# A change to a kernel

A Trainium2 kernel in raw Bass. Each change is traced through the code before it is run; then its result is given, and at the end why.

## The inputs

From the reference program:

~~~python
kernel_name = 'mk_adj_preln_d4_adj_r2_318d94'
~~~

The reference program's inputs, by name, type and shape:

~~~text
x: float32 [2048, 128]
adj: float32 [2048, 2048]
L1_gnn_W: float32 [128, 256]
L1_gnn_b: float32 [128]
L2_gnn_conv_w: float32 [7, 128, 128]
L2_gnn_conv_b: float32 [7, 128]
L2_gnn_pool_w: float32 [3, 128]
L2_gnn_bn_g: float32 [7, 128]
L2_gnn_bn_b: float32 [7, 128]
L3_gnn_weight: float32 [256, 128]
~~~

## The kernel

This version passes the check below. Parts that the changes do not touch are left out, as marked.

~~~python
import concourse.bass as bass
from concourse import mybir
from contextlib import ExitStack
F32 = mybir.dt.float32
F16 = mybir.dt.float16
BF16 = mybir.dt.bfloat16
I32 = mybir.dt.int32
U32 = mybir.dt.uint32
ALU = mybir.AluOpType
ACT = mybir.ActivationFunctionType
AX = mybir.AxisListType
P = 128
N0 = 2048
NL = [N0 >> l for l in range(4)]
TL = [n // P for n in NL]
QL = [max(1, n // 512) for n in NL]
CW = [min(512, n) for n in NL]
S = 2048.0
SY = 16.0
LN_EPS = 1e-5
BN_EPS = 1e-5
CLAMP = 9.0109139
GL = [0, 1, 2, 3, 2, 1, 0]
SPLIT = (1, 3)
RANKS_BEFORE = {3: 2, 4: 1, 5: 0}
class Banks:
    def __init__(self, full, free):
        self.full, self.free = full, free
        self.count = [0] * 8
        self.at = {}
        self.turn = {"aux": 0}
    def plan(self, stage, n, banks=None, first=0):
        for i in range(first, first + n):
            b = banks[i % len(banks)] if banks else 4 + self.turn["aux"] % 4
            if not banks:
                self.turn["aux"] += 1
            self.at[(stage, i)] = (b, self.count[b])
            self.count[b] += 1
    def bank(self, stage, i=0):
        return self.at[(stage, i)][0]
    def wait_free(self, pe, stage, i=0):
        b, nth = self.at[(stage, i)]
        if nth:
            pe.wait_ge(self.free[b], nth)
    def filled(self, ins, stage, i=0):
        ins.then_inc(self.full[self.at[(stage, i)][0]], 1)
    def wait_full(self, eng, stage, i=0):
        b, nth = self.at[(stage, i)]
        eng.wait_ge(self.full[b], nth + 1)
    def read(self, ins, stage, i=0):
        ins.then_inc(self.free[self.at[(stage, i)][0]], 1)
    def wait_read(self, eng, stage, i=0):
        b, nth = self.at[(stage, i)]
        eng.wait_ge(self.free[b], nth + 1)
class Steps:
    def __init__(self, eng, sem):
        self.eng, self.sem, self.n = eng, sem, 0
    def did(self, ins):
        ins.then_inc(self.sem, 1)
        self.n += 1
    def settle(self):
        self.eng.wait_ge(self.sem, self.n)
def graph_stack_kernel(nc, x, adj, sage_w, sage_b, conv_w, conv_b, pool_w, bn_g, bn_b, cat_w, out):
    ctx = ExitStack()
    with ctx:
        def sb(name, shape, dt=F32):
            return ctx.enter_context(nc.sbuf_tensor(name, shape, dt))
        sems = {}
        def sem(name):
            if name not in sems:
                sems[name] = ctx.enter_context(nc.semaphore(name))
            return sems[name]
        atp_dram = [nc.dram_tensor(f"adjT_part{j}", [N0, N0], F16).ap() for j in range(2)]
        a_dram = {l: nc.dram_tensor(f"a{l}_rows", [NL[l], NL[l]], F32).ap() for l in (1, 2)}
        at_dram = {l: nc.dram_tensor(f"a{l}T_rows", [NL[l], NL[l]], F32).ap() for l in (1, 2)}
        pay_dram = [nc.dram_tensor(f"features{l}", [NL[l], P], F32).ap() for l in range(3)]
        ps = ctx.enter_context(nc.psum_tensor("ps", [P, 8, 512], F32))
# ... lines 78 to 151 left out
        def lsel(l):
            return view(big, 64, [TL[l], NL[l + 1]]), view(big, 80, [TL[l], NL[l + 1]])
# ... lines 154 to 184 left out
        permf = sb("permf", [P, 8])
        full = [sem(f"bank{b}_full") for b in range(8)]
        free = [sem(f"bank{b}_free") for b in range(8)]
        bk = Banks(full, free)
        def between(g, n):
            return {1: {0: [("dnrow", 0)], 2: [("dnrow", 1)],
                        **{3 + i: [("nat", i // 2, i % 2)] for i in range(12)}},
                    2: {0: [("dnrow", 0), ("nat", 0, 0)], **{rt: [("nat", rt, 0)] for rt in range(1, 4)}},
                    3: {0: [("dnrow", 0), ("rankrow", 0)]},
                    4: {0: [("rankrow", 0)], 1: [("rankrow", 1)]},
                    5: {2 * q: [("rankrow", q)] for q in range(4)}}[g].get(n, [])
        def nat_in_pooling(l, t):
            return [(6 + t // 2, t % 2)] if l == 1 and t < 4 else []
        accs = [0, 1, 2, 3]
        bk.plan("setup", 1)
        bk.plan("pnorm", 1)
        bk.plan("msg", 4, accs)
        bk.plan("adjT", 64)
        bk.plan("csum0", 1)
        bk.plan("msg_nat", 1)
        bk.plan("csum1", 1)
        bk.plan("msg_nat", 3, first=1)
        bk.plan("prod1", 4, accs)
        for q, stage in enumerate(["dnrow0", "dnrow0", "hT1", "hT1", "dnrow0", "dnrow0", "hT1", "hT1"]):
            bk.plan(stage, 1, first=(0, 1, 0, 1, 2, 3, 2, 3)[q])
        bk.plan("out1", 4)
        def plan_gcn(g):
            q = QL[GL[g]]
            for c in range(q):
                if g == 0:
                    bk.plan("hT2", 1, [bk.bank("out1", 0)], first=c)
                    bk.plan("y0", 1, [bk.bank("out1", 1 + c % 2)], first=c)
                else:
                    bk.plan(f"y{g}", 1, first=c)
            if g in (1, 2, 3):
                bk.plan(f"rowsum{g}", 1)
            bk.plan(f"conv{g}", q, accs)
            if g == 6:
                bk.plan("dnrow0b", 4)
            elif g:
                for n in range(q * TL[GL[g]]):
                    for kind, *i in between(g, n):
                        if kind == "nat":
                            bk.plan(f"nat{GL[g]}_{i[0]}_{i[1]}", 1)
                        else:
                            bk.plan(f"dnrow{g}" if kind == "dnrow" else f"rankrow{RANKS_BEFORE[g]}", 1, first=i[0])
        def plan_pool(l):
            bk.plan(f"score{l}", QL[l], accs)
# ... lines 233 to 288 left out
 "cmp_used": [(l, TL[l] - 1) for l in levels],
# ... lines 290 to 303 left out
        def at(name, stage, n):
            before = 0
            for s, total in signals[name]:
                if s == stage:
                    return sem(name), before + n
                before += total
            raise KeyError((name, stage))
        def aux(stage, i=0):
            return ps[:, bk.bank(stage, i), :]
        def xin_of(g):
            return {0: hT, 1: feat1, 2: feat2, 3: feat3, 4: xin, 5: xin, 6: hT}[g]
        def z_of(g):
            return zT0 if GL[g] == 0 else zTs
        def bn_out(g):
            return {0: res[0], 1: res[1], 2: res[2], 3: zTs, 4: zTs, 5: zTs, 6: zT0}[g]
        def scratch(l):
            if l == 0:
                return srow0, cmp0, pay0, xs0
            return srow_s, cmp_s, pay_s, xs_s
        def blk(t):
            return slice((t % 4) * P, (t % 4 + 1) * P)
        def chunk_tiles(l, q):
            return range(4 * q, min(4 * q + 4, TL[l]))
        def normed(eng, s, c):
            if s:
                eng.wait_ge(*at("ln_h", s, 2 * c + 2))
            eng.wait_ge(*at("ln_h_act", s, 2 * c + 2 if s else 4 * c + 4))
        def ring_row_in(eng, it):
            eng.wait_ge(sem(f"row_in{it % 4}"), 16 * (it // 4 + 1))
        def sel_read(eng, l, c):
            if l == 1:
                bk.wait_read(eng, f"sel0_{c}_0")
                bk.wait_read(eng, f"sel0_{c}_1")
            else:
                bk.wait_read(eng, f"sel{l - 1}_{c}")
        def cmps(l, t):
            return 2 * (t + 1) - (1 if t == TL[l] - 1 else 0)
# ... lines 341 to 370 left out
            def pay_out(l):
                for q in range(QL[l]):
                    bk.wait_read(sp, f"pay{l}", q)
                sp.dma_start(pay_dram[l].rearrange("(t p) d -> p t d", p=P), scratch(l)[2][:, 0:TL[l], :])\
                    .then_inc(sem("pay_out"), 16)
# ... lines 376 to 385 left out
            def at_lo_in(jt):
                sp.dma_start(at_lo[:, jt:jt + 4, :],
                             atp_dram[1][jt * P:(jt + 4) * P, :].rearrange("(t p) k -> p t k", p=P))\
                    .then_inc(sem("at_lo_back"), 16)
# ... lines 390 to 448 left out
            def gather(dst, src, index, done):
                nc.gpsimd.indirect_dma_start(
                    out=dst, out_offset=None, in_=src,
                    in_offset=bass.IndirectOffsetOnAxis(index, 0)).then_inc(done, 16)
            def gather_features(l):
                pool.wait_ge(*at("pay_out", l, 16))
                for t in range(TL[l + 1]):
                    gather(scratch(l)[3][:, t, :], pay_dram[l], perm[l][:, t:t + 1].bitcast(U32), sem("xs_in"))
            def unit_diag(l, c):
                sel_read(pool, l, c)
                b = aT[l][:, c, c * P:(c + 1) * P]
                nc.gpsimd.affine_select(out=b, in_=b, compare_op=ALU.not_equal, fill=1.0,
                                        base=0, pattern=[[-1, P]], channel_multiplier=1)\
                    .then_inc(sem("unit"), 1)
# ... lines 463 to 467 left out
            def p0(c):
                return perm[0][:, c:c + 1].bitcast(U32)
            def gather_l0(rt):
                if rt >= 3:
                    bk.wait_full(pool, f"selL0_{rt - 3}", 3)
                gather(g_ring[rt % 3], adj, p0(rt), sem(f"g_in{rt % 3}"))
            def gather_b0(c):
                if c >= 2:
                    bk.wait_full(pool, f"selB0_{c - 2}", 3)
                for j in range(2):
                    gather(b_ring[c % 2][j], atp_dram[j], p0(c), sem(f"b_in{c % 2}"))
# ... lines 479 to 511 left out
        def _(act):
            def copy_out(stage, i, dst, src, **kw):
                bk.wait_full(act, stage, i)
                bk.read(nc.scalar.activation(dst, src, ACT.Copy, **kw), stage, i)
            def layernorm(s, behind=lambda c: None):
                def std(c):
                    cs = slice(4 * c, 4 * c + 4)
                    act.wait_ge(*at("ln_mv", s, 4 * c + 4))
                    nc.scalar.activation(lnp[:, 0, cs], mv[:, cs, 1], ACT.Sqrt,
                                         bias=eps[:, 2:3] if s in SPLIT else eps[:, 0:1],
                                         scale=1.0 / (S * S) if s in SPLIT else 1.0).then_inc(sem("ln_std"), 1)
                def rest(c):
                    act.wait_ge(*at("ln_r", s, c + 1))
                    for t in range(4 * c + (2 if s else 0), 4 * c + 4):
                        nc.scalar.activation(h_nat[:, t, :], x_nat[:, t, :], ACT.Relu,
                                             bias=lnp[:, 2, t:t + 1], scale=lnp[:, 1, t:t + 1])\
                            .then_inc(sem("ln_h_act"), 1)
                    if s in SPLIT:
                        normed(act, s, c)
                        nc.scalar.activation(xh[:, 4 * c:4 * c + 4, :], h_nat[:, 4 * c:4 * c + 4, :],
                                             ACT.Relu).then_inc(sem("x_hi"), 1)
                for c in range(4):
                    std(c)
                    rest(c)
                    behind(c)
# ... lines 537 to 556 left out
            for q in range(4):
                copy_out("msg", q, zT0[:, q * 512:(q + 1) * 512], ps[:, q, :])
            def hT_out(stage, scale, chunks=range(4)):
                for q in chunks:
                    bk.wait_full(act, stage, q)
                    bk.read(nc.scalar.activation(hT[:, q * 512:(q + 1) * 512], aux(stage, q), ACT.Relu, scale=scale),
                            stage, q)
            def product_out(stage):
                for q in range(4):
                    copy_out(stage, q, zT0[:, q * 512:(q + 1) * 512], ps[:, q, :], scale=1.0 / (S * S))
            def degree_root(l):
                act.wait_ge(*at("deg", l, 2))
                nc.scalar.activation(degs[:, 1, 0:TL[l]], degs[:, 0, 0:TL[l]], ACT.Sqrt)\
                    .then_inc(sem("deg_root"), 1)
            def dn_row_out(l, stage, chunks=None):
                for q in chunks or range(QL[l]):
                    copy_out(stage, q, dn_row[l][:, q * CW[l]:(q + 1) * CW[l]], aux(stage, q)[:, 0:CW[l]],
                             scale=1.0 / (S * SY) if l == 0 else 1.0)
            def natural(l, rt, q):
                if rt >= 2 and q == 0 and l == 1:
                    act.wait_ge(*at(f"a_out_{rt % 2}", l, 16 * (rt // 2)))
                copy_out(f"nat{l}_{rt}_{q}", 0, nst[l][rt][:, q * CW[l]:(q + 1) * CW[l]],
                         aux(f"nat{l}_{rt}_{q}")[:, 0:CW[l]])
            def conv(g):
                l, w = GL[g], CW[GL[g]]
                if g in (1, 2, 3):
                    degree_root(l)
                act.wait_ge(*at("dn", l, 1))
                if l == 0:
                    act.wait_ge(sem("dny"), 1)
                for q in range(QL[l]) if g else []:
                    bk.wait_full(act, f"y{g}", q)
                    ts = chunk_tiles(l, q)
                    for t in ts:
                        src = aux(f"y{g}", q)[:, blk(t)]
                        if l == 0:
                            nc.scalar.activation(xh[:, t, :], src, ACT.Copy, scale=dny[:, t:t + 1])\
                                .then_inc(sem("y_hi"), 1)
                        else:
                            ins = nc.scalar.activation(ys[:, t, :], src, ACT.Copy, scale=dn[l][:, t:t + 1])
                            if t == ts[-1]:
                                bk.read(ins, f"y{g}", q)
                if g == 6:
                    dn_row_out(0, "dnrow0b")
                for n in range(QL[l] * TL[l]) if l else []:
                    for kind, *i in between(g, n):
                        if kind == "nat":
                            natural(l, *i)
                        elif kind == "dnrow":
                            dn_row_out(l, f"dnrow{l}", i)
                        else:
                            up, q = RANKS_BEFORE[g], i[0]
                            copy_out(f"rankrow{up}", q, rank_row[up][:, q * CW[up]:(q + 1) * CW[up]],
                                     aux(f"rankrow{up}", q)[:, 0:CW[up]])
                act.wait_ge(*at("bn_mv", g, 1))
                nc.scalar.activation(bnp[:, 2:3], bnp[:, 1:2], ACT.Sqrt, bias=eps[:, 1:2])\
                    .then_inc(sem("bn_std"), 1)
                act.wait_ge(*at("bn_par", g, 1))
                for q in range(QL[l]):
                    sl = slice(q * w, (q + 1) * w)
                    nc.scalar.activation(bn_out(g)[:, sl], z_of(g)[:, sl], ACT.Identity,
                                         bias=bnp[:, 5:6], scale=bnp[:, 4:5]).then_inc(sem("bn"), 1)
            def pooling(l):
                cmp = scratch(l)[1]
                for t in range(TL[l]):
                    if t < TL[l] - 1:
                        b = (t + 1) * P
                        act.wait_ge(*at("cmp", l, cmps(l, t)))
                        if t:
                            act.wait_ge(*at("passed", l, t))
                        nc.scalar.activation(passed_junk[l][:, 0:NL[l] - b], cmp[t % 4][:, b:NL[l]], ACT.Copy,
                                             accum_out=passed[:, t:t + 1]).then_inc(sem("passed"), 1)
                    for rt, q in nat_in_pooling(l, t):
                        natural(l, rt, q)
                bk.wait_read(act, f"scol{l}")
                nc.scalar.activation(vals[:, 0:TL[l]], scol[:, 0:TL[l]], ACT.Tanh).then_inc(sem("vals"), 1)
                act.wait_ge(*at("vals", l, 1))
                pay = scratch(l)[2]
                for q in range(QL[l]):
                    bk.wait_full(act, f"pay{l}", q)
                    ts = chunk_tiles(l, q)
                    for t in ts:
                        ins = nc.scalar.activation(pay[:, t, 0:P], aux(f"pay{l}", q)[:, blk(t)],
                                                   ACT.Copy, scale=vals[:, t:t + 1])
                        if t == ts[-1]:
                            bk.read(ins, f"pay{l}", q)
            def kept_features(l):
                dst = {0: feat1, 1: feat2, 2: feat3}[l]
                for q in range(QL[l + 1]):
                    w = CW[l + 1]
                    copy_out(f"xs{l}", q, dst[:, q * w:(q + 1) * w], aux(f"xs{l}", q)[:, 0:w])
            layernorm(1)
            degree_root(0)
            dn_row_out(0, "dnrow0", [0, 1])
            hT_out("hT1", 1.0 / S, [0, 1])
            dn_row_out(0, "dnrow0", [2, 3])
            hT_out("hT1", 1.0 / S, [2, 3])
            product_out("prod1")
            def first_y(c):
                hT_out("hT2", 1.0, [c])
                bk.wait_full(act, "y0", c)
                nc.scalar.activation(xh[:, 4 * c:4 * c + 4, :], aux("y0", c).rearrange("p (a b) -> p a b", a=4),
                                     ACT.Copy).then_inc(sem("y_hi"), 1)
            layernorm(2, first_y)
            conv(0)
            pooling(0)
            def sel_l0(rt):
                for q in range(4):
                    bk.wait_full(act, f"selL0_{rt}", q)
                    nc.scalar.activation(sel_l[0][:, 4 * q:4 * q + 4, rt * P:(rt + 1) * P],
                                         aux(f"selL0_{rt}", q).rearrange("p (a b) -> p a b", a=4), ACT.Copy, scale=S)\
                        .then_inc(sem("sel_hi"), 1)
# ... lines 669 to 676 left out
            def sel0_out(c):
                if c == 0:
                    act.wait_ge(*at("pay_out", 0, 16))
                for half in range(2):
                    copy_out(f"sel0_{c}_{half}", 0, aT[1][:, c, half * 512:(half + 1) * 512],
                             ps[:, bk.bank(f"sel0_{c}_{half}"), :], scale=1.0 / (S * S))
            for rt in range(4):
                sel_l0(rt)
# ... lines 685 to 714 left out
            for g, l in ((3, 2), (4, 1), (5, 0)):
                up_natural(l)
                conv(g + 1)
            layernorm(3)
            hT_out("hT3", 1.0 / S)
            product_out("prod3")
        @block.vector
        def _(dve):
            own = Steps(dve, sem("dve_own"))
            V = nc.vector
# ... lines 725 to 727 left out
            def layernorm(s, ready, behind=lambda c: None):
                def moments(c):
                    ready(c)
                    for t in range(4 * c, 4 * c + 4):
                        own.did(V.bn_stats(stats[:, t, :], x_nat[:, t, :]))
                    own.settle()
                    for t in range(4 * c, 4 * c + 4):
                        V.bn_aggr(mv[:, t, :], stats[:, t, :]).then_inc(sem("ln_mv"), 1)
                def rest(c):
                    cs = slice(4 * c, 4 * c + 4)
                    dve.wait_ge(*at("ln_std", s, c + 1))
                    own.did(V.reciprocal(lnp[:, 1, cs], lnp[:, 0, cs]))
                    own.settle()
                    if s == 2:
                        own.did(V.tensor_tensor(lnp[:, 1, cs], lnp[:, 1, cs], dny[:, cs], ALU.mult))
                        own.settle()
                    V.scalar_tensor_tensor(lnp[:, 2, cs], mv[:, cs, 0], -1.0, lnp[:, 1, cs], ALU.mult, ALU.mult)\
                        .then_inc(sem("ln_r"), 1)
                    if s:
                        dve.wait_ge(*at("ln_r", s, c + 1))
                        for t in (4 * c, 4 * c + 1):
                            V.tensor_scalar(h_nat[:, t, :], x_nat[:, t, :], lnp[:, 1, t:t + 1],
                                            lnp[:, 2, t:t + 1], ALU.mult, ALU.add).then_inc(sem("ln_h"), 1)
                def low(c):
                    cs = slice(4 * c, 4 * c + 4)
                    dve.wait_ge(*at("x_hi", s, c + 1))
                    V.scalar_tensor_tensor(xl[:, cs, :].rearrange("p a b -> p (a b)"),
                                           h_nat[:, cs, :].rearrange("p a b -> p (a b)"), 0.0,
                                           xh[:, cs, :].rearrange("p a b -> p (a b)"), ALU.max, ALU.subtract)\
                        .then_inc(sem("x_lo"), 1)
                for c in range(4):
                    moments(c)
                    if c and s in SPLIT:
                        low(c - 1)
                    rest(c)
                    if c:
                        behind(c - 1)
                if s in SPLIT:
                    low(3)
                behind(3)
            bk.wait_read(dve, "setup")
            own.did(V.tensor_scalar(neg_g[:, :], cols[:, 7:14], -1.0, None, ALU.mult))
            V.tensor_tensor(degs[:, 0, 0:3], cols[:, 21:24], cols[:, 21:24], ALU.mult).then_inc(sem("pool_sq"), 1)
            bk.wait_read(dve, "pnorm")
            own.did(V.reciprocal(rnorm[:, 0:3], rnorm[:, 3:6]))
            layernorm(0, lambda c: dve.wait_ge(sem("x_in"), 16))
            for it in range(16):
                for q in range(4):
                    u = 4 * it + q
                    dve.wait_ge(sem("at_hi"), u + 1)
                    dst = [a[:, 4 * q:4 * q + 4, it * P:(it + 1) * P] for a in atp]
                    bk.read(V.scalar_tensor_tensor(dst[1], aux("adjT", u).rearrange("p (a b) -> p a b", a=4), S,
                                                   dst[0], ALU.mult, ALU.subtract), "adjT", u)
                if it % 2 and it < 15:
                    V.reduce_sum(rows[:, it:it + 1], ring[it % 4], axis=AX.X).then_inc(sem("rows_dve"), 1)
            def inverse_sums(part, ts):
                stage = f"csum{part}"
                bk.wait_full(dve, stage)
                bk.read(V.tensor_copy(csum[:, 0, ts], aux(stage)[:, ts]), stage)
                bk.wait_read(dve, stage)
                own.did(V.tensor_scalar(csum[:, 1, ts], csum[:, 0, ts], 0.0, None, ALU.is_equal))
                own.settle()
                own.did(V.tensor_tensor(csum[:, 0, ts], csum[:, 0, ts], csum[:, 1, ts], ALU.add))
# ... lines 791 to 807 left out
            def degrees(l):
# ... lines 809 to 818 left out
                own.settle()
                V.tensor_scalar(degs[:, 2, 0:n], degs[:, 0, 0:n], 0.0, None, ALU.is_gt).then_inc(sem("deg"), 1)
                dve.wait_ge(*at("deg", l, 1))
                V.tensor_scalar(degs[:, 0, 0:n], degs[:, 0, 0:n], 1e-30, None, ALU.max).then_inc(sem("deg"), 1)
                dve.wait_ge(*at("deg_root", l, 1))
                own.did(V.reciprocal(degs[:, 1, 0:n], degs[:, 1, 0:n]))
# ... lines 825 to 827 left out
                if l == 0:
                    V.tensor_scalar(dny[:, :], dn[0][:, :], SY, None, ALU.mult).then_inc(sem("dny"), 1)
            def dn_blocks(l, stage):
                for q in range(QL[l]):
# ... lines 832 to 839 left out
            def add_sage(q):
                bk.wait_full(dve, "out1", q)
                xc = x_nat[:, 4 * q:4 * q + 4, :].rearrange("p a b -> p (a b)")
                bk.read(V.tensor_tensor(biased, aux("out1", q).rearrange("p (a b) -> p a b", a=4),
                                        sageb.unsqueeze(1).to_broadcast([P, 4, P]), ALU.add), "out1", q)
                bk.wait_read(dve, "out1", q)
                V.scalar_tensor_tensor(xc, biased.rearrange("p a b -> p (a b)"), 0.0, xc, ALU.max, ALU.add)\
                    .then_inc(sem("x_out1"), 1)
                dve.wait_ge(sem("x_out1"), q + 1)
            dve.wait_ge(sem("dny"), 1)
            def first_y_low(c):
                dve.wait_ge(*at("y_hi", 0, c + 1))
                bk.read(V.tensor_tensor(xl[:, 4 * c:4 * c + 4, :], aux("y0", c).rearrange("p (a b) -> p a b", a=4),
                                        xh[:, 4 * c:4 * c + 4, :], ALU.subtract), "y0", c)
            layernorm(2, add_sage, first_y_low)
            def conv(g, stage_dn):
                l, w = GL[g], CW[GL[g]]
                if g == 6:
                    for q in range(4):
                        dve.wait_ge(*at("y_hi", g, 4 * q + 4))
                        dve.wait_ge(sem("dny"), 1)
                        for t in chunk_tiles(0, q):
                            ins = V.scalar_tensor_tensor(xl[:, t, :], aux(f"y{g}", q)[:, blk(t)], dny[:, t:t + 1],
                                                         xh[:, t, :], ALU.mult, ALU.subtract)
                        bk.read(ins, f"y{g}", q)
                if g == 6:
                    dn_blocks(0, "dnrow0b")
                if g in RANKS_BEFORE:
                    up = RANKS_BEFORE[g]
                    for q in range(QL[up]):
                        if q:
                            bk.wait_full(dve, f"rankrow{up}", q - 1)
                        for t in chunk_tiles(up, q):
                            V.tensor_scalar(rank_diag[:, t % 4, :], ident16[:, :], rank[up][:, t:t + 1], None,
                                            ALU.mult).then_inc(sem("rank_diag"), 1)
                def scaled(q):
                    bk.wait_read(dve, stage_dn, q)
                    bk.wait_full(dve, f"conv{g}", q)
                    sl = slice(q * w, (q + 1) * w)
                    z = z_of(g)[:, sl]
                    bk.read(V.tensor_tensor(z, ps[:, q, 0:w], dn_row[l][:, sl], ALU.mult), f"conv{g}", q)
                    bk.wait_read(dve, f"conv{g}", q)
                    if g == 6:
                        V.tensor_scalar(z, z, cols[:, g:g + 1], None, ALU.add).then_inc(sem("z"), 1)
                    else:
                        V.tensor_scalar(z, z, cols[:, g:g + 1], 0.0, ALU.add, ALU.max).then_inc(sem("z"), 1)
                    dve.wait_ge(*at("z", g, q + 1))
                    own.did(V.bn_stats(bnst[:, q, :], z))
                for q in range(QL[l]):
                    scaled(q)
                own.settle()
                V.bn_aggr(bnp[:, 0:2], bnst[:, 0:QL[l], :]).then_inc(sem("bn_mv"), 1)
                dve.wait_ge(*at("bn_std", g, 1))
                own.did(V.reciprocal(bnp[:, 3:4], bnp[:, 2:3]))
                own.settle()
                own.did(V.tensor_tensor(bnp[:, 6:7], bnp[:, 3:4], neg_g[:, g:g + 1], ALU.mult))
                own.did(V.tensor_tensor(bnp[:, 4:5], bnp[:, 3:4], cols[:, 7 + g:8 + g], ALU.mult))
                own.settle()
                V.scalar_tensor_tensor(bnp[:, 5:6], bnp[:, 0:1], bnp[:, 6:7], cols[:, 14 + g:15 + g],
                                       ALU.mult, ALU.add).then_inc(sem("bn_par"), 1)
            def pooling(l):
                n, w = NL[l], CW[l]
                srow, cmp = scratch(l)[0:2]
                V.tensor_scalar(pool_b, ones[:, :], cols[:, 21 + l:22 + l], rnorm[:, l:l + 1], ALU.mult, ALU.mult)\
                    .then_inc(sem("pool_b"), 1)
                for q in range(QL[l]):
                    bk.wait_full(dve, f"score{l}", q)
                    bk.read(V.tensor_scalar(srow[:, q * w:(q + 1) * w], ps[:, q, 0:w], CLAMP, -CLAMP,
                                            ALU.min, ALU.max), f"score{l}", q)
                for q in range(QL[l]):
                    bk.wait_read(dve, f"score{l}", q)
                bk.wait_full(dve, f"scol{l}")
                bk.read(V.tensor_copy(scol[:, 0:TL[l]], aux(f"scol{l}")[:, 0:TL[l]]), f"scol{l}")
                bk.wait_read(dve, f"scol{l}")
                dve.wait_ge(sem("index_col"), 3)
                for t in range(TL[l]):
                    m, tie, a, b = cmp[t % 4], ties[t % 2], t * P, (t + 1) * P
                    if t >= 2:
                        dve.wait_ge(*at("cmp", l, cmps(l, t - 2)))
                    if t >= 4:
                        dve.wait_ge(*at("cmp_used", l, t - 3))
                        dve.wait_ge(*at("passed", l, t - 3))
                    own.did(V.scalar_tensor_tensor(tie, srow[:, a:b], scol[:, t:t + 1], below,
                                                   ALU.is_equal, ALU.mult))
                    if b < n:
                        V.tensor_scalar(m[:, b:n], srow[:, b:n], scol[:, t:t + 1], None, ALU.is_le)\
                            .then_inc(sem("cmp"), 1)
                    own.settle()
                    V.scalar_tensor_tensor(m[:, a:b], srow[:, a:b], scol[:, t:t + 1], tie, ALU.is_lt, ALU.add)\
                        .then_inc(sem("cmp"), 1)
                last = TL[l] - 1
                dve.wait_ge(*at("passed", l, last))
                own.did(V.tensor_tensor(passed[:, 0:last], later[:, 16 - TL[l]:15], passed[:, 0:last], ALU.subtract))
                own.did(V.memset(passed[:, last:last + 1], 0.0))
                own.settle()
                bk.wait_full(dve, f"rank{l}")
                bk.read(V.tensor_tensor(rank[l][:, :], aux(f"rank{l}")[:, 0:TL[l]], passed[:, 0:TL[l]], ALU.add),
                        f"rank{l}")
                bk.wait_read(dve, f"rank{l}")
                dve.wait_ge(*at("iota", l, 1))
                iota, hot = (iota16, hot0) if l == 0 else (iota_s, hot_s)
                k = NL[l + 1]
                for t in range(TL[l]):
                    if t >= 4:
                        dve.wait_ge(*at("hot_used", l, t - 3))
                    V.tensor_scalar(hot[t % 4][:, 0:k], iota[:, 0:k], rank[l][:, t:t + 1], None, ALU.is_equal)\
                        .then_inc(sem("hot"), 1)
                bk.wait_full(dve, f"perm{l}")
                if l == 0:
                    own.did(V.tensor_copy(permf[:, :], aux("perm0")[:, 0:8]))
                bk.read(V.tensor_copy(perm[l][:, :], aux(f"perm{l}")[:, 0:TL[l + 1]]), f"perm{l}")
            conv(0, "dnrow0")
            pooling(0)
            def sel_l0(rt):
                dve.wait_ge(sem(f"g_in{rt % 3}"), 16 * (rt // 3 + 1))
                g = g_ring[rt % 3]
                V.scalar_tensor_tensor(g, iota16, permf[:, rt:rt + 1], g, ALU.is_equal, ALU.add)\
                    .then_inc(sem("g_unit"), 1)
            def sel_l0_low(rt):
                for q in range(4):
                    dve.wait_ge(sem("sel_hi"), 4 * rt + q + 1)
                    dst = [a[:, 4 * q:4 * q + 4, rt * P:(rt + 1) * P] for a in sel_l]
                    bk.read(V.scalar_tensor_tensor(dst[1], aux(f"selL0_{rt}", q).rearrange("p (a b) -> p a b", a=4),
                                                   S, dst[0], ALU.mult, ALU.subtract), f"selL0_{rt}", q)
# ... lines 964 to 1033 left out
            def add_unet(q):
                bk.wait_full(dve, "unet_nat", q)
                xc = x_nat[:, 4 * q:4 * q + 4, :].rearrange("p a b -> p (a b)")
                bk.read(V.tensor_tensor(xc, aux("unet_nat", q), xc, ALU.add), "unet_nat", q)
                bk.wait_read(dve, "unet_nat", q)
# ... lines 1039 to 1044 left out
        def _(pe):
            T = nc.tensor
            def transposes(stage, q, src, n):
                bk.wait_free(pe, stage, q)
                for i in range(n):
                    ins = T.transpose(aux(stage, q)[:, i * P:(i + 1) * P], src(i), ident[:, :])
                bk.filled(ins, stage, q)
# ... lines 1052 to 1059 left out
            for it in range(16):
# ... lines 1061 to 1080 left out
                if it < 15:
                    ins.then_inc(sem("row_used_pe"), 1)
            def column_sums(part, jts):
                pe.wait_ge(sem("colacc"), 16)
                bk.wait_free(pe, f"csum{part}")
                for jt in jts:
                    ins = T.matmul(aux(f"csum{part}")[:, jt:jt + 1], colacc[:, jt * P:(jt + 1) * P], ones[:, 0:1],
                                   start=True, stop=True)
                bk.filled(ins, f"csum{part}")
            def to_natural(stage, ready, src, l, chunks=None):
                for q in chunks or range(QL[l]):
                    ready(q)
                    transposes(stage, q, lambda i: src[:, (4 * q + i) * P:(4 * q + i + 1) * P],
                               len(chunk_tiles(l, q)))
            def h_transposed_chunk(s, q):
                normed(pe, s, q)
                transposes(f"hT{s}", q, lambda i: h_nat[:, 4 * q + i, :], 4)
            def h_transposed(s):
                for q in range(4):
                    h_transposed_chunk(s, q)
            def repeat_dn(l, stage, chunks=None):
                for q in chunks or range(QL[l]):
                    pe.wait_ge(*at("dn_blocks", stage, chunk_tiles(l, q)[-1] + 1))
                    bk.wait_free(pe, stage, q)
                    bk.filled(T.matmul(aux(stage, q)[:, 0:CW[l]], ones[:, :],
                                       diag[:, 0:len(chunk_tiles(l, q)), :].rearrange("p a b -> p (a b)"),
                                       start=True, stop=True), stage, q)
            def product(stage, ready, correction, passes, ahead=lambda c: None, hooks={}):
                for q in range(4):
                    bk.wait_free(pe, stage, q)
                def step(k, pairs, start=False, stop=False, only=range(4)):
                    for n, (j, xx) in enumerate(pairs):
                        for q in only:
                            ins = T.matmul(ps[:, q, :], xx[:, k, :], atp[j][:, k, q * 512:(q + 1) * 512],
                                           start=start and n == 0, stop=stop and n == len(pairs) - 1,
                                           skip_group_check=True)
                            if stop and n == len(pairs) - 1:
                                bk.filled(ins, stage, q)
                for s, (wait, pairs) in enumerate(passes):
                    wait()
                    last = s == len(passes) - 1
                    for c in range(3 if last else 4):
                        if s == 0:
                            ready(c)
                        a = 4 * c
                        if s == 0 and c == 0:
                            step(0, pairs, start=True)
                            a = 1
                        if s == 0 and c < 3:
                            with pe.Fori(a, 4 * c + 2) as k:
                                step(k, pairs)
                            ahead(c + 1)
                            a = 4 * c + 2
                        with pe.Fori(a, 4 * c + 4) as k:
                            step(k, pairs)
                        for hook in hooks.get((s, c), []):
                            hook()
                if s == 0:
                    ready(3)
                for q in range(4):
                    with pe.Fori(12, 15) as k:
                        step(k, pairs, only=[q])
                    for k in range(4 * q, 4 * q + 4):
                        for xx in (xh, xl):
                            T.matmul(ps[:, q, blk(k)], xx[:, k, :], correction[:, :],
                                     start=False, stop=False, skip_group_check=True)
                    step(15, pairs, stop=True, only=[q])
            both = [(0, xh), (0, xl), (1, xh)]
            def x_ready(s):
                def wait(c):
                    pe.wait_ge(*at("x_hi", s, c + 1))
                    pe.wait_ge(*at("x_lo", s, c + 1))
                return wait
            column_sums(0, range(0, 4))
            to_natural("msg_nat", lambda q: bk.wait_read(pe, "msg", q), zT0, 0, [0])
            column_sums(1, range(4, 16))
            to_natural("msg_nat", lambda q: bk.wait_read(pe, "msg", q), zT0, 0, [1, 2, 3])
            for q in range(4):
                bk.wait_read(pe, "adjT", 60 + q)
            pe.wait_ge(sem("at_hi"), 64)
            product("prod1", x_ready(1), minus_s, [(lambda: None, both)], hooks={
                (0, 0): [lambda: repeat_dn(0, "dnrow0", [0])],
                (0, 1): [lambda: repeat_dn(0, "dnrow0", [1]), lambda: h_transposed_chunk(1, 0),
                         lambda: h_transposed_chunk(1, 1), lambda: repeat_dn(0, "dnrow0", [2])],
                (0, 2): [lambda: repeat_dn(0, "dnrow0", [3]), lambda: h_transposed_chunk(1, 2),
                         lambda: h_transposed_chunk(1, 3)]})
            def dense_out(s, w1, w2):
                for q in range(4):
                    bk.wait_read(pe, f"hT{s}", q)
                    bk.wait_read(pe, f"prod{s}", q)
                    bk.wait_free(pe, f"out{s}", q)
                    for t in range(4 * q, 4 * q + 4):
                        o, c = aux(f"out{s}", q)[:, blk(t)], slice(t * P, (t + 1) * P)
                        T.matmul(o, hT[:, c], w1, start=True, stop=False)
                        ins = T.matmul(o, zT0[:, c], w2, start=False, stop=True)
                    bk.filled(ins, f"out{s}", q)
            pe.wait_ge(sem("sagewT"), 1)
            dense_out(1, sagewT[:, 0:128], sagewT[:, 128:256])
            pe.wait_ge(sem("w_in"), 16)
            def natural(l, rt, q):
                transposes(f"nat{l}_{rt}_{q}", 0, lambda i: aT[l][:, 4 * q + i, rt * P:(rt + 1) * P],
                           len(chunk_tiles(l, q)))
            def row_sums(l):
# ... lines 1184 to 1186 left out
                if l < 3:
                    pe.wait_ge(*at("asum", l, TL[l] - 2))
                first = asum[l] if l < 3 else aT[l][:, 0, :]
                bk.wait_free(pe, f"rowsum{l}")
                for t in range(TL[l]):
                    sl = slice(t * P, (t + 1) * P)
                    o = aux(f"rowsum{l}")[:, t:t + 1]
                    T.matmul(o, first[:, sl], ones[:, 0:1], start=True, stop=False)
                    ins = T.matmul(o, aT[l][:, TL[l] - 1, sl], ones[:, 0:1], start=False, stop=True)
                bk.filled(ins, f"rowsum{l}")
            def conv(g, ready, passes=None):
                l, w = GL[g], CW[GL[g]]
                def y(q):
                    ready(q)
                    bk.wait_free(pe, f"y{g}", q)
                    for t in chunk_tiles(l, q):
                        ins = T.matmul(aux(f"y{g}", q)[:, blk(t)], xin_of(g)[:, t * P:(t + 1) * P], cw[:, g, :],
                                       start=True, stop=True)
                    bk.filled(ins, f"y{g}", q)
                if l == 0:
                    y(0)
                    hooks = {(0, 3): [lambda: repeat_dn(0, "dnrow0b", [0])],
                             (1, 0): [lambda: repeat_dn(0, "dnrow0b", [1])],
                             (1, 1): [lambda: repeat_dn(0, "dnrow0b", [2])],
                             (1, 2): [lambda: repeat_dn(0, "dnrow0b", [3])]} if g == 6 else {}
                    product(f"conv{g}", lambda c: bk.wait_read(pe, f"y{g}", c), plus_s,
                            passes or [(lambda: None, both)], y, hooks)
                    return
                for q in range(QL[l]):
                    y(q)
                if g in (1, 2, 3):
                    row_sums(l)
                def rank_rows(q):
                    up = RANKS_BEFORE[g]
                    ts = chunk_tiles(up, q)
                    pe.wait_ge(*at("rank_diag", up, ts[-1] + 1))
                    bk.wait_free(pe, f"rankrow{up}", q)
                    bk.filled(T.matmul(aux(f"rankrow{up}", q)[:, 0:CW[up]], ones16[:, :],
                                       rank_diag[:, 0:len(ts), :].rearrange("p a b -> p (a b)"),
                                       start=True, stop=True), f"rankrow{up}", q)
                for q in range(QL[l]):
                    bk.wait_free(pe, f"conv{g}", q)
                for q in range(QL[l]):
                    bk.wait_read(pe, f"y{g}", q)
                for q in range(QL[l]):
                    for k in range(TL[l]):
                        last = k == TL[l] - 1
                        if last:
                            for kk in chunk_tiles(l, q):
                                T.matmul(ps[:, q, blk(kk)], ys[:, kk, :], ident[:, :], start=False, stop=False,
                                         skip_group_check=True)
                        ins = T.matmul(ps[:, q, 0:w], ys[:, k, :], aT[l][:, k, q * w:(q + 1) * w],
                                       start=(k == 0), stop=last, skip_group_check=True)
                        if last:
                            bk.filled(ins, f"conv{g}", q)
                        for kind, *i in between(g, q * TL[l] + k):
                            if kind == "nat":
                                natural(l, *i)
                            elif kind == "dnrow":
                                repeat_dn(l, f"dnrow{l}", i)
                            else:
                                rank_rows(*i)
            def pooling(l):
                srow, cmp = scratch(l)[0:2]
                w = CW[l]
                pe.wait_ge(*at("pool_b", l, 1))
                for q in range(QL[l]):
                    pe.wait_ge(*at("bn", l, q + 1))
                    bk.wait_free(pe, f"score{l}", q)
                    bk.filled(T.matmul(ps[:, q, 0:w], pool_b, res[l][:, q * w:(q + 1) * w], start=True, stop=True),
                              f"score{l}", q)
                bk.wait_free(pe, f"scol{l}")
                for t in range(TL[l]):
                    bk.wait_read(pe, f"score{l}", t // 4)
                    ins = T.transpose(aux(f"scol{l}")[:, t:t + 1], srow[0:1, t * P:(t + 1) * P], ident[0:1, 0:1])
                bk.filled(ins, f"scol{l}")
                bk.wait_free(pe, f"rank{l}")
                for t in range(TL[l]):
                    pe.wait_ge(*at("cmp", l, cmps(l, t)))
                    for u in range(t, TL[l]):
                        ins = T.matmul(aux(f"rank{l}")[:, u:u + 1], cmp[t % 4][:, u * P:(u + 1) * P], ones_bf[:, :],
                                       start=(t == 0 and u == 0), stop=(t == TL[l] - 1 and u == TL[l] - 1),
                                       skip_group_check=True)
                    if t < TL[l] - 1:
                        ins.then_inc(sem("cmp_used"), 1)
                    else:
                        bk.filled(ins, f"rank{l}")
                    for rt, q in nat_in_pooling(l, t):
                        natural(l, rt, q)
                hot = hot0 if l == 0 else hot_s
                pe.wait_ge(sem("index_col"), 3)
                bk.wait_free(pe, f"perm{l}")
                for t in range(TL[l]):
                    pe.wait_ge(*at("hot", l, t + 1))
                    for u in range(TL[l + 1]):
                        ins = T.matmul(aux(f"perm{l}")[:, u:u + 1], hot[t % 4][:, u * P:(u + 1) * P],
                                       index16[:, t:t + 1], start=(t == 0 and u == 0),
                                       stop=(t == TL[l] - 1 and u == TL[l + 1] - 1), skip_group_check=True)
                    if t < TL[l] - 1:
                        ins.then_inc(sem("hot_used"), 1)
                bk.filled(ins, f"perm{l}")
                to_natural(f"pay{l}", lambda q: None, res[l], l)
            def features_transposed(l):
                pe.wait_ge(*at("xs_in", l, 16 * TL[l + 1]))
                for q in range(QL[l + 1]):
                    transposes(f"xs{l}", q, lambda i: scratch(l)[3][:, 4 * q + i, :], len(chunk_tiles(l + 1, q)))
            def h2_ready(q):
                h_transposed_chunk(2, q)
                bk.wait_read(pe, "hT2", q)
            conv(0, h2_ready)
            pooling(0)
            def sel_l0(rt):
                pe.wait_ge(sem("g_unit"), rt + 1)
                for q in range(4):
                    transposes(f"selL0_{rt}", q, lambda i: g_ring[rt % 3][:, (4 * q + i) * P:(4 * q + i + 1) * P], 4)
            def sel_b0(c):
                pe.wait_ge(sem(f"b_in{c % 2}"), 32 * (c // 2 + 1))
                for q in range(4):
                    bk.wait_free(pe, f"selB0_{c}", q)
                    o = aux(f"selB0_{c}", q).bitcast(F16)
                    for i in range(8):
                        k = 8 * (q % 2) + i
# ... lines 1309 to 1311 left out
            def sel_product(c, halves, ks=(0, 16)):
                if ks[0] == 0:
                    for q in range(4):
                        bk.wait_read(pe, f"selB0_{c}", q)
                    for half in halves:
                        bk.wait_free(pe, f"sel0_{c}_{half}")
                def step(k, start=False, stop=False):
                    for n, (jb, jl) in enumerate(((0, 0), (0, 1), (1, 0))):
                        for half in halves:
                            ins = T.matmul(ps[:, bk.bank(f"sel0_{c}_{half}"), :], sel_b[c % 3][jb][:, k, :],
                                           sel_l[jl][:, k, half * 512:(half + 1) * 512],
                                           start=start and n == 0, stop=stop and n == 2, skip_group_check=True)
                            if stop and n == 2:
                                bk.filled(ins, f"sel0_{c}_{half}")
                first, last = ks[0] == 0, ks[1] == 16
                if first:
                    step(0, start=True)
                with pe.Fori(ks[0] + first, ks[1] - last) as k:
                    step(k)
                if last:
                    step(15, stop=True)
            for rt in range(4):
                sel_l0(rt)
# ... lines 1335 to 1352 left out
            for l in (1, 2, 3):
                conv(l, lambda q: bk.wait_read(pe, f"xs{l - 1}", q))
                if l == 3:
                    break
# ... lines 1357 to 1378 left out
            for g, l in ((3, 2), (4, 1), (5, 0)):
# ... lines 1380 to 1396 left out
                if l == 0:
                    conv(6, lambda q: bk.wait_read(pe, "upin0", q),
                         [(lambda: pe.wait_ge(sem("at_hi_back"), 64), both[:2]),
                          (lambda: pe.wait_ge(sem("at_lo_back"), 64), both[2:])])
                else:
                    conv(g + 1, lambda q: bk.wait_read(pe, f"upin{l}", q))
            to_natural("unet_nat", lambda q: pe.wait_ge(*at("bn", 6, q + 1)), zT0, 0)
            product("prod3", x_ready(3), minus_s, [(lambda: None, both)])
# ... lines 1405 to 1407 left out
_INS = ["x", "adj", "L1_gnn_W", "L1_gnn_b", "L2_gnn_conv_w", "L2_gnn_conv_b", "L2_gnn_pool_w",
        "L2_gnn_bn_g", "L2_gnn_bn_b", "L3_gnn_weight"]
def kernel(**inputs):
# ... lines 1411 to 1416 left out
    for name in _INS:
        a = _np.ascontiguousarray(inputs[name])
        arrays[f"in_{name}"] = a
        args.append(nc.dram_tensor(f"in_{name}", a.shape, _mybir.dt.from_np(a.dtype), kind="ExternalInput").ap())
    args.append(nc.dram_tensor("out", (N0, P), F32, kind="ExternalOutput").ap())
# ... lines 1422 to 1425 left out
~~~

## The check

Each version is built for the chip and then run in the instruction-level simulator with its race detector on. The run must end, and the outputs must be finite and agree with the reference within bounds. A version can fail by a data race, a semaphore race, a deadlock, NaN or inf, wrong values, a read of memory that it has not written, or a refusal by the build. The simulator fills memory that was never written with NaN and refuses most reads of bytes that still belong to an earlier tile.

## Change 1, to the kernel above

~~~diff
--- before.py
+++ after.py
@@ -205,15 +205,15 @@
         bk.plan("csum1", 1)
         bk.plan("msg_nat", 3, first=1)
         bk.plan("prod1", 4, accs)
-        for q, stage in enumerate(["dnrow0", "dnrow0", "hT1", "hT1", "dnrow0", "dnrow0", "hT1", "hT1"]):
-            bk.plan(stage, 1, first=(0, 1, 0, 1, 2, 3, 2, 3)[q])
+        for q, stage in enumerate(["dnrow0", "hT1", "hT1", "dnrow0"] * 2):
+            bk.plan(stage, 1, first=(0, 0, 1, 1, 2, 2, 3, 3)[q])
         bk.plan("out1", 4)
         def plan_gcn(g):
             q = QL[GL[g]]
             for c in range(q):
                 if g == 0:
-                    bk.plan("hT2", 1, [bk.bank("out1", 0)], first=c)
-                    bk.plan("y0", 1, [bk.bank("out1", 1 + c % 2)], first=c)
+                    bk.plan("hT2", 1, [bk.bank("out1", c)], first=c)
+                    bk.plan("y0", 1, [bk.bank("out1", c)], first=c)
                 else:
                     bk.plan(f"y{g}", 1, first=c)
             if g in (1, 2, 3):
@@ -647,10 +647,10 @@
                     copy_out(f"xs{l}", q, dst[:, q * w:(q + 1) * w], aux(f"xs{l}", q)[:, 0:w])
             layernorm(1)
             degree_root(0)
-            dn_row_out(0, "dnrow0", [0, 1])
-            hT_out("hT1", 1.0 / S, [0, 1])
-            dn_row_out(0, "dnrow0", [2, 3])
-            hT_out("hT1", 1.0 / S, [2, 3])
+            for q in (0, 2):
+                dn_row_out(0, "dnrow0", [q])
+                hT_out("hT1", 1.0 / S, [q, q + 1])
+                dn_row_out(0, "dnrow0", [q + 1])
             product_out("prod1")
             def first_y(c):
                 hT_out("hT2", 1.0, [c])
@@ -757,14 +757,10 @@
                         .then_inc(sem("x_lo"), 1)
                 for c in range(4):
                     moments(c)
-                    if c and s in SPLIT:
-                        low(c - 1)
                     rest(c)
-                    if c:
-                        behind(c - 1)
-                if s in SPLIT:
-                    low(3)
-                behind(3)
+                    if s in SPLIT:
+                        low(c)
+                    behind(c)
             bk.wait_read(dve, "setup")
             own.did(V.tensor_scalar(neg_g[:, :], cols[:, 7:14], -1.0, None, ALU.mult))
             V.tensor_tensor(degs[:, 0, 0:3], cols[:, 21:24], cols[:, 21:24], ALU.mult).then_inc(sem("pool_sq"), 1)
@@ -1105,7 +1101,7 @@
                     bk.filled(T.matmul(aux(stage, q)[:, 0:CW[l]], ones[:, :],
                                        diag[:, 0:len(chunk_tiles(l, q)), :].rearrange("p a b -> p (a b)"),
                                        start=True, stop=True), stage, q)
-            def product(stage, ready, correction, passes, ahead=lambda c: None, hooks={}):
+            def product(stage, ready, correction, passes, ahead=lambda c, part: None, hooks={}):
                 for q in range(4):
                     bk.wait_free(pe, stage, q)
                 def step(k, pairs, start=False, stop=False, only=range(4)):
@@ -1129,8 +1125,10 @@
                         if s == 0 and c < 3:
                             with pe.Fori(a, 4 * c + 2) as k:
                                 step(k, pairs)
-                            ahead(c + 1)
-                            a = 4 * c + 2
+                            ahead(c + 1, 0)
+                            step(4 * c + 2, pairs)
+                            ahead(c + 1, 1)
+                            a = 4 * c + 3
                         with pe.Fori(a, 4 * c + 4) as k:
                             step(k, pairs)
                         for hook in hooks.get((s, c), []):
@@ -1159,11 +1157,10 @@
                 bk.wait_read(pe, "adjT", 60 + q)
             pe.wait_ge(sem("at_hi"), 64)
             product("prod1", x_ready(1), minus_s, [(lambda: None, both)], hooks={
-                (0, 0): [lambda: repeat_dn(0, "dnrow0", [0])],
-                (0, 1): [lambda: repeat_dn(0, "dnrow0", [1]), lambda: h_transposed_chunk(1, 0),
-                         lambda: h_transposed_chunk(1, 1), lambda: repeat_dn(0, "dnrow0", [2])],
-                (0, 2): [lambda: repeat_dn(0, "dnrow0", [3]), lambda: h_transposed_chunk(1, 2),
-                         lambda: h_transposed_chunk(1, 3)]})
+                (0, 1): [lambda: repeat_dn(0, "dnrow0", [0]), lambda: h_transposed_chunk(1, 0),
+                         lambda: h_transposed_chunk(1, 1), lambda: repeat_dn(0, "dnrow0", [1])],
+                (0, 2): [lambda: repeat_dn(0, "dnrow0", [2]), lambda: h_transposed_chunk(1, 2),
+                         lambda: h_transposed_chunk(1, 3), lambda: repeat_dn(0, "dnrow0", [3])]})
             def dense_out(s, w1, w2):
                 for q in range(4):
                     bk.wait_read(pe, f"hT{s}", q)
@@ -1203,14 +1200,20 @@
                         ins = T.matmul(aux(f"y{g}", q)[:, blk(t)], xin_of(g)[:, t * P:(t + 1) * P], cw[:, g, :],
                                        start=True, stop=True)
                     bk.filled(ins, f"y{g}", q)
+                def y_ahead(c, part):
+                    if g == 0 and part == 0:
+                        h_transposed_chunk(2, c)
+                    elif part:
+                        y(c)
                 if l == 0:
-                    y(0)
+                    y_ahead(0, 0)
+                    y_ahead(0, 1)
                     hooks = {(0, 3): [lambda: repeat_dn(0, "dnrow0b", [0])],
                              (1, 0): [lambda: repeat_dn(0, "dnrow0b", [1])],
                              (1, 1): [lambda: repeat_dn(0, "dnrow0b", [2])],
                              (1, 2): [lambda: repeat_dn(0, "dnrow0b", [3])]} if g == 6 else {}
                     product(f"conv{g}", lambda c: bk.wait_read(pe, f"y{g}", c), plus_s,
-                            passes or [(lambda: None, both)], y, hooks)
+                            passes or [(lambda: None, both)], y_ahead, hooks)
                     return
                 for q in range(QL[l]):
                     y(q)
@@ -1290,10 +1293,7 @@
                 pe.wait_ge(*at("xs_in", l, 16 * TL[l + 1]))
                 for q in range(QL[l + 1]):
                     transposes(f"xs{l}", q, lambda i: scratch(l)[3][:, 4 * q + i, :], len(chunk_tiles(l + 1, q)))
-            def h2_ready(q):
-                h_transposed_chunk(2, q)
-                bk.wait_read(pe, "hT2", q)
-            conv(0, h2_ready)
+            conv(0, lambda q: bk.wait_read(pe, "hT2", q))
             pooling(0)
             def sel_l0(rt):
                 pe.wait_ge(sem("g_unit"), rt + 1)
~~~

### Trace

1. Hunks in order.
 - Plan of `dnrow0`/`hT1`: new order over auxiliary PSUM banks 4 to 7.
 - `plan_gcn(0)`: `hT2` and `y0` chunk c both go to the bank of `out1` chunk c.
 - ACT: copy-outs of `dnrow0` and `hT1` reordered.
 - DVE `layernorm`: `low(c)` and `behind(c)` follow `rest(c)` at once, instead of one chunk later; touches `xl`, `x_hi`, `x_lo`, `y_hi`.
 - PE `product`: `ahead` takes a part; step 4c+2 is unrolled between the two parts.
 - PE `prod1` hooks: new positions.
 - PE `conv`: `y_ahead` splits the transpose of `h_nat` from `y`; `h2_ready` goes away.

2. Bank arithmetic. `setup` and `pnorm` take turns 0 and 1, `adjT` 2 to 65, `csum0` 66, `msg_nat` 0 at 67, `csum1` 68, `msg_nat` 1 to 3 at 69 to 71. The new list zipped with `(0, 0, 1, 1, 2, 2, 3, 3)` gives dn0, hT0, hT1, dn1, dn2, hT2, hT3, dn3 on turns 72 to 79, hence banks 4, 5, 6, 7, 4, 5, 6, 7. `out1` takes turns 80 to 83, banks 4 to 7. Eight turns are used before and after, and explicit banks do not advance `turn`, so later stages keep their banks; only their counts move, by plan.

3. Does PE fill in that order? Hooks at (0,1): dn0, hT 0, hT 1, dn1. At (0,2): dn2, hT 2, hT 3, dn3. `prod1` has one pass, so c runs over 0, 1, 2 and both hook keys are reached. ACT runs, for q = 0, dn0, hT 0 and 1, dn1, then the same from q = 2. All three orders agree, so each `free` count is met by the fill it was planned for.

4. Could the `dnrow0` chain hang? ACT issues `degree_root(0)` after `layernorm(1)`, and `degrees` waits for `deg_root`. `repeat_dn` waits on `dn_blocks` with chunks ascending 0 to 3, each reached once. The chain needs nothing from PE beyond earlier chunks of `dnrow0` if `diag` is recycled by `wait_full`; the body of `dn_blocks` is left out, but PE still serves its chunks in ascending order. PE then meets `ready(3)`, fed by ACT and DVE before those steps. No cycle is visible.

5. DVE `layernorm(1)`, c = 0: `moments(0)` raises `ln_mv` to 4; ACT `std(0)` raises `ln_std`; DVE `rest(0)` gives `ln_r` 1 and `ln_h` 2; ACT `rest(0)` adds `ln_h_act` 2, passes `normed(act, s, c)` and raises `x_hi`. `low(0)` waits `x_hi` at c+1 = 1. ACT next waits `ln_mv` 8, which DVE gives after `low(0)`. Neither needs the other's later item. c = 2 and c = 3 repeat this with `ln_mv` 12 and 16. `low` reads `h_nat` tiles from both engines; `x_hi` follows `normed`, so both sets are complete.

6. Does an earlier `low(0)` hit an old reader of `xl`? It used to follow `ready(1)`, whose body (`add_message`, `inverse_sums` use) is partly left out, and so is the placement of `xl`. In the printed code nothing earlier reads `xl` by name. An alias with a buffer last read before the chunk 1 message cannot be excluded, nor is it shown. For s = 3, `conv(6)` was the last reader of `xl` and its result lies upstream of `unet_nat`, so that write is ordered.

7. `layernorm(2)`, c = 0. `add_sage(0)` waits full of `out1` 0, which PE fills in `dense_out` before conv 0. DVE reads bank 4 and frees it. DVE `rest(0)`, ACT `rest(0)`. PE runs `y_ahead(0, 0)`: `normed(pe, 2, 0)`, `wait_free` for `hT2` 0, which is the read of `out1` 0. ACT `hT_out("hT2", 1.0, [0])` frees bank 4; PE `y(0)` waits that read and fills `y0` 0 in bank 4. ACT reads it into `xh`, raises `y_hi`; DVE `first_y_low(0)` reads it and frees it. PE `ready(0)` then passes.

8. Would the former banks have hung under the earlier `behind(0)`? `y0` 0 in bank 5 would need `out1` 1 read, and that read would sit behind `first_y_low(0)`. The bank change removes this: `y0` c needs only bank 4+c, already drained by `add_sage(c)`. So the two edits fit together.

9. Middle trip, c = 1: inside chunk 0 PE does step 0, Fori(1, 2), transposes of chunk 1, step 2, then `y(1)`, then Fori(3, 4). The transpose waits DVE `rest(1)`, reached after `first_y_low(0)`, which PE fed before the product. Last, c = 3: in chunk 2, Fori(8, 10), transposes 3, step 10, `y(3)`, Fori(11, 12), then `ready(3)` waits its read. Bank 7 holds `out1` 3, `hT2` 3, `y0` 3 in turn. No hang.

10. Are k steps lost or doubled? Chunk 0: 0, 1, 2, 3. Chunk 1: 4 and 5, 6, 7. Chunk 2: 8 and 9, 10, 11. The tail covers 12 to 14 and 15. `start` is set only on step 0, in banks 0 to 3; `step(4 * c + 2, pairs)` passes an integer as `step(0)` does. The `first_mm` flag clears bits of its own bank only, as the Trainium skill's PSUM page states, and auxiliary work stays in banks 4 to 7.

11. Bank collisions or mixed semaphore increments? In bank 4+c DVE reads `out1`, ACT reads `hT2`, ACT then DVE read `y0`; the last pair is ordered by `y_hi`, the others through PE's `wait_free` and `wait_full`. Increments of `free[b]` by the two engines are thereby chained. `scol0` on bank 4 waits `y0` 0 read by count.

12. Overwrites: ACT writes `hT` chunk c after full of `hT2` c, behind all `dense_out` matmuls, which complete in program order by the Trainium skill's TensorE page. `xh` is written after full of `y0` c, behind `prod1`. `xl` follows `y_hi`. `h_nat` for s = 2 is written after `out1`, itself behind the `hT1` transposes.

13. conv 6: part 0 does nothing, part 1 calls `y(c)`; `y_ahead(0, 1)` covers chunk 0. Its planned order y 0 to 3, then `dnrow0b`, holds. The default lambda takes both arguments; `prod3` uses it.

14. Weighing: the riskiest new access is `y0` c in the bank just used by `hT2` c; `bk.wait_read(pe, "hT2", q)` with `wait_free` closes it. The one open point is the earlier `low(0)` against unseen placement and `add_message`. The forecast is a pass.

Verdict before the run: it passes the check (chance of passing: 88 in 100).

### Result

The version passed the check.

## Why change 1 passed

A near version deadlocked:

~~~text
DeadlockException: Deadlock detected!
simulate(): machine quiescent with 46 timeline(s) still parked — deadlock:
  core 0 I-127: parked on SemWait { wait: SyncWait { sync_type: semaphore, id: 114, ant_name: Some("bank6_free"), wait_mode: sem_ge_imm, wait_value: Some(24), wait_reg: None }, receive_overhead_ns: 0 }
  core 0 I-1814: parked on SemWait { wait: SyncWait { sync_type: semaphore, id: 168, ant_name: Some("y_hi"), wait_mode: sem_ge_imm, wait_value: Some(1), wait_reg: None }, receive_overhead_ns: 7 }
[cut]
~~~

From that version to this one:

~~~diff
--- before.py
+++ after.py
@@ -213,6 +213,6 @@
             for c in range(q):
                 if g == 0:
-                    bk.plan("hT2", 1, [bk.bank("out1", 0)], first=c)
-                    bk.plan("y0", 1, [bk.bank("out1", 1 + c % 2)], first=c)
+                    bk.plan("hT2", 1, [bk.bank("out1", c)], first=c)
+                    bk.plan("y0", 1, [bk.bank("out1", c)], first=c)
                 else:
                     bk.plan(f"y{g}", 1, first=c)
~~~

The riskiest place is where DVE now runs `behind(c)` straight after `rest(c)`. In `layernorm(2, add_sage, first_y_low)` it parks on `dve.wait_ge(*at("y_hi", 0, c + 1))` before `add_sage(c + 1)` has drained the next `out1` chunk.

The near version placed `y0` by `bk.bank("out1", 1 + c % 2)`. `out1` holds banks 4 to 7 (turns 80 to 83), so `y0` 0 sat in bank 5 with `out1` 1. PE's `wait_free` for `y0` 0 needs the read in `add_sage(1)`. That read lies behind `first_y_low(0)`, which waits for `y_hi`, which ACT raises only after PE fills `y0` 0. The message shows this wait: `y_hi` at 1. The `bank6_free` wait at 24 is likely a later stage: through `y0` 3 that plan gives bank 6 only 23 uses. The PE and ACT waits of the cycle are not in the printed part, so those two links come from the code.

`bk.plan("y0", 1, [bk.bank("out1", c)], first=c)` and the same for `hT2` keep chunk c in bank 4+c, which `add_sage(c)` has already drained. In the starting kernel `behind(c - 1)` came after `moments(c)`, which protected bank 5. The rule comes from the code: a bank's earlier reader must not stand behind a wait for its next fill.

The trace in hindsight. The forecast was right. Step 8 decided it: it named the `out1` 1, `y0` 0, `first_y_low(0)` cycle that the near version's message supports, and step 7 traced the order that works.

Step 11 rested on left-out lines of `plan_pool` for "`scol0` on bank 4". Step 4 assumed how `diag` is recycled in `dn_blocks`. Step 6 left open whether an earlier `low(0)` meets an older user of the memory of `xl`. The pass, with the race detector on, settles these doubts for the simulator; it settles nothing about a chip.

To carry over. When an in-order engine's loop is changed to finish chunk c before draining chunk c+1, recheck every bank plan: the next fill for chunk c must not need a bank that only the c+1 drain frees.
